# A change to a kernel

A Trainium2 kernel in raw Bass. Each change is traced through the code before it is run; then its result is given, and at the end why.

## The inputs

The reference program's inputs, by name, type and shape:

~~~text
L0_attn_a_x: float32 [16, 512, 128]
L0_attn_a_Wqk: float32 [128, 256]
L0_attn_a_bqk: float32 [256]
L0_attn_a_Wv: float32 [128, 128]
L0_attn_a_bv: float32 [128]
L0_attn_a_Wn: float32 [128, 16]
L0_attn_a_bn: float32 [16]
L0_attn_a_Wo: float32 [128, 128]
L0_attn_a_bo: float32 [128]
L0_attn_b_wq: float32 [128, 128]
L0_attn_b_bq: float32 [128]
L0_attn_b_wk: float32 [128, 128]
L0_attn_b_bk: float32 [128]
L0_attn_b_wv: float32 [128, 128]
L0_attn_b_bv: float32 [128]
L0_attn_b_wo: float32 [128, 128]
L0_attn_b_bo: float32 [128]
L0_ffn_router_w: float32 [128, 16]
L0_ffn_gate_w: float32 [16, 128, 128]
L0_ffn_up_w: float32 [16, 128, 128]
L0_ffn_down_w: float32 [16, 128, 128]
~~~

## The kernel

This version passes the check below. Parts that the changes do not touch are left out, as marked.

~~~python
from contextlib import ExitStack
import concourse.bass as bass
from concourse import mybir
F32 = mybir.dt.float32
BF16 = mybir.dt.bfloat16
I32 = mybir.dt.int32
U32 = mybir.dt.uint32
ALU = mybir.AluOpType
ACT = mybir.ActivationFunctionType
AX = mybir.AxisListType
P = 128
D = 128
# ... lines 13 to 16 left out
E = 16
K = 2
B = 16
SEQ = 512
TB = SEQ // P
# ... lines 22 to 26 left out
SPAN = K * CAP + UR
# ... lines 28 to 36 left out
DUMMY = E * SPAN
UNSENT = DUMMY + UR
# ... lines 39 to 46 left out
LOWEST = -3.0e38
SLOTU = 8
EPS = 1e-5
# ... lines 50 to 55 stand in the diff
        def sb(name, shape, dt=F32):
            return ctx.enter_context(nc.sbuf_tensor(name, shape, dt))
        def pb(name):
# ... lines 59 to 61 left out
        dispA = nc.dram_tensor("dispA", [DUMMY + UR, D], F32).ap()
        dispB = nc.dram_tensor("dispB", [DUMMY + UR, D], F32).ap()
# ... lines 64 to 68 left out
        sent_at = sb("sent", [P, NT * K])
        expt = sb("expt", [P, NT * K])
        slots = sb("slots", [P, NT * K], I32)
# ... lines 72 to 93 left out
        before = sb("before", [P, P], BF16)
# ... lines 95 to 108 left out
        kbase = sb("kbase", [P, TB, K])
        st = sb("st", [P, 2 * TB, 6])
        mv = sb("mv", [P, 2 * TB, 2])
# ... lines 112 to 124 stand in the diff
        lexp = sb("lexp", [P, TB, E])
        lsum = sb("lsum", [P, TB])
        linv = sb("linv", [P, TB])
# ... lines 128 to 142 left out
        sli = [sb(f"sli{h}", [P, TB * K], I32) for h in range(2)]
        slg = [sb(f"slg{h}", [P, TB * K], I32) for h in range(2)]
# ... lines 145 to 171 left out
        tableA = sb("tableA", [1, 2 * UNITS], I32)
        tableB = sb("tableB", [1, 2 * UNITS], I32)
        table = (tableA, tableB)
        tails = sb("tails", [1, E], I32)
# ... lines 176 to 213 left out
        names = ("w_in w_in2 vm_zero consts1 consts2 consts3 headof_done qbias_done ms0 ms1 wnr x_in0 x_in1 bias_added " + " ".join(f"{k}_{n}" for k in ("att", "ffn") for n in "xn_ready tp_done xT_ready".split()) + " stats moments rs rstd_ready "
# ... lines 215 to 217 left out
                 "w_ready sent0 sent1 counts_done tb table_done tables zeroed stored_all "
                 "xe_in0 xe_in1 xe_tp xeT_ready unit_w_ready gu_done silu_done hid_done y_done y_ready xe_in2 xe_in3 y_out0 y_out1 "
                 "slg_ready got0 got1 comb0 combined "
# ... lines 221 to 227 stand in the diff
            return bass.ds(b * TB, TB)
        x_b = w["x"].rearrange("b (t p) d -> b p t d", p=P)
        out_b = out.rearrange("b (t p) d -> b p t d", p=P)
        WLOADS = 20
        def settle(eng):
            eng.sem_inc(s["settled"], 1)
        AHEAD = 16
        def each_batch(eng, body):
# ... lines 236 to 241 left out
            body(B - 1, B // 2 - 1, 1, next=False, fetch=False)
        def each_batch_b(eng, body):
# ... lines 244 to 249 left out
            body(B - 1, B // 2 - 1, 1, next=False, fetch=False)
        def each_four(eng, body):
            body(0, 0, 0, 0, last=False, before=False)
            body(1, 0, 1, 1, before=False)
            for i in range(B // 4 - 1):
                for k in range(4):
# ... lines 256 to 261 stand in the diff
                row = eng.value_load(tails[0:1, e:e + 1], min_val=0, max_val=DUMMY - UR)
                eng.dma_start(disp[seg % 2][bass.ds(row, UR), :].rearrange("(p a) d -> p (a d)", a=UT),
                              zeros[:, :]).then_inc(s["zeroed"], 16)
# ... lines 265 to 273 left out
        def _(sp):
            for h in range(2):
                sp.sem_inc(s[f"y_out{h}"], AHEAD)
# ... lines 277 to 308 left out
            for area in disp:
                sp.dma_start(area[DUMMY:DUMMY + UR, :].rearrange("(p a) d -> p (a d)", a=UT), zeros[:, :]).then_inc(s["zeroed"], 16)
# ... lines 311 to 316 left out
            def load(seg, g):
# ... lines 318 to 320 left out
                rows = nc.values_load_multi_w_load_instructions(
                    table[seg % 2][0:1, g * GU:g * GU + GU], engines=[mybir.EngineType.SP], min_val=0, max_val=DUMMY)[1]
# ... lines 323 to 325 left out
            def begin(seg):
# ... lines 327 to 331 left out
                for h in range(2):
                    sp.wait_ge(s[f"sent{h}"], 16 * TB * K * END[seg] // 2)
# ... lines 334 to 360 left out
            for i in range(B):
                sp.wait_ge(s["combined"], i + 1 + B)
                sp.dma_start(out_b[i], xs[:, tiles_of(i), :]).then_inc(s["x_out"], 16)
# ... lines 364 to 370 stand in the diff
            pool.memset(zeros[:, :], 0.0).then_inc(s["consts1"], 1)
            pool.memset(block8[:, :], 1.0)
            pool.memset(causal[:, :], 1.0)
            pool.memset(before[:, :], 1.0)
            pool.memset(headrow[:, :, :], 0.0)
            pool.memset(headpos[:, :, :], 0.0)
# ... lines 377 to 382 stand in the diff
            pool.wait_ge(s["ms0"], K)
            pool.affine_select(out=ident[:, :], in_=ident[:, :], compare_op=ALU.not_equal, fill=1.0, base=0,
                               pattern=[[-1, P]], channel_multiplier=1)
# ... lines 386 to 408 left out
            def send(g, i, h):
                pool.wait_ge(s["slots_ready"], g + 1)
                area = disp[second(g)]
                if g == HALFB:
                    pool.wait_ge(s["zeroed"], 16 * (4 + E))
                for j in range(TB):
# ... lines 415 to 425 stand in the diff
                    pool.wait_ge(s["past_done"], nth_second(g) + 1)
                    pool.tensor_scalar(keep[:, :, :], past_cap[:, :, :], 0.0, None, ALU.is_lt)
                else:
                    pool.tensor_scalar(keep[:, :, :], rank[:, :, :], float(CAP), None, ALU.is_lt)
                pool.tensor_tensor(soff[:, :, :], rank[:, :, :], ksign[:, :, :], ALU.mult).then_inc(s["soff_done"], 1)
                pool.wait_ge(s["sbase_done"], g + 1)
                pool.wait_ge(s["soff_done"], g + 1)
                pool.tensor_tensor(sgo[:, :, :], sbase[:, :, :], soff[:, :, :], ALU.add).then_inc(s["sgo_done"], 1)
                pool.tensor_tensor(wts[:, cols].rearrange("p (t k) -> p t k", k=K), topw[:, :, :], keep[:, :, :], ALU.mult)
                pool.wait_ge(s["sgo_done"], g + 1)
                pool.tensor_tensor(sval[:, :, :], sgo[:, :, :], keep[:, :, :], ALU.mult).then_inc(s["sval_done"], 1)
                pool.tensor_copy(expt[:, cols].rearrange("p (t k) -> p t k", k=K), topf[:, :, :])
                pool.wait_ge(s["sval_done"], g + 1)
                pool.tensor_scalar(sli[h][:, :].rearrange("p (t k) -> p t k", k=K), sval[:, :, :], float(UNSENT), None,
# ... lines 440 to 448 stand in the diff
                for j in range(TB * K):
                    pool.indirect_dma_start(
                        out=yg[h][:, j, :], out_offset=None, in_=ybuf[second(g)],
                        in_offset=bass.IndirectOffsetOnAxis(ap=slg[h][:, j:j + 1], axis=0),
                    ).then_inc(s[f"got{h}"], 16)
            def add_bias(b, g, row):
                pool.wait_ge(s["att_xn_ready"], g + 1)
                xb = xs[:, tiles_of(b), :]
                pool.tensor_tensor(xb, xb, row[:, :].unsqueeze(1).to_broadcast([P, TB, D]), ALU.add).then_inc(s["bias_added"], 1)
# ... lines 458 to 477 left out
            def attention_a(b, u, h, last=True, next=True, fetch=True, before=True):
# ... lines 479 to 481 left out
                add_bias(b, b, a_bo)
                if not next:
                    for g in range(NX):
# ... lines 485 to 499 stand in the diff
            def stored(seg):
                for h in range(2):
                    pool.wait_ge(s[f"y_out{h}"], AHEAD + 16 * (seg + 1) * GRP // 2)
            for g in range(NX):
                copies(1, g)
# ... lines 505 to 512 stand in the diff
            def key_differences(n, k):
                pool.wait_ge(s["bkT_ready"], n + 1)
# ... lines 515 to 520 stand in the diff
                pool.wait_ge(s[kind + "_scaled"], n - B + 1)
                pool.tensor_tensor(dst[:, :, :], dst[:, :, :], nmr[:, at].unsqueeze(2).to_broadcast([P, TB, D]),
                                   ALU.add).then_inc(s[kind + "_xn_ready"], 1)
            def body(b, u, h, x, last=True, next=True, fetch_=True, before=True):
                if not next:
# ... lines 526 to 533 left out
                if next:
                    key_differences(b + 1, 1 - h)
                add_bias(b, b + B, b_bo)
# ... lines 537 to 555 stand in the diff
                copies(3, g)
            stored(2)
            fetch(B, 0)
# ... lines 559 to 564 left out
        def _(act):
# ... lines 566 to 569 left out
            act.wait_ge(s["wnr"], 2)
            def turned(n, kind, dst, src=bank[0]):
                act.wait_ge(s[kind + "_tp_done"], n + 1)
# ... lines 573 to 580 stand in the diff
                                          scale=rstd[:, at:at + 1])
                last.then_inc(s[kind + "_xn_ready"], 1)
            def route_exp(g):
# ... lines 584 to 599 left out
            def attention_a(b, u, h, last=True, next=True, fetch=True, before=True):
# ... lines 601 to 604 left out
                if next:
                    turned(b + 1, "att", xnT, bank[3])
                    log_scale(b + 1)
# ... lines 608 to 614 stand in the diff
            apply_norm(0, 0, xna, "att", 0, 0)
            turned(0, "att", xnT, bank[3])
            log_scale(0)
            keys_turns(0, 0)
            apply_norm(1, 1, xna, "att", 0, 1)
# ... lines 620 to 622 left out
            def experts(seg, pieces=None):
# ... lines 624 to 639 left out
                for g in range(G):
# ... lines 641 to 643 left out
                    if 2 <= g < G - 2:
                        copies(g + 2, weights_of(mybir.EngineType.Activation, seg, g + 2, 1))
                    if pieces:
# ... lines 647 to 653 stand in the diff
                    route_exp(B - 1)
            act.wait_ge(s["w_in2"], 16 * 11)
            experts(0, chain_a)
# ... lines 657 to 687 left out
            def body(b, u, h, x, last=True, next=True, fetch=True, before=True):
                for n in range(PAIRS):
# ... lines 690 to 692 left out
                    if before and n == 5:
                        turned(b - 2 + B, "ffn", xfT)
                    if next and n == 7:
# ... lines 696 to 698 left out
                    if next and 9 <= n < 13:
# ... lines 700 to 704 left out
                    if next and n == 18:
# ... lines 706 to 725 left out
            def pieces(g):
                if g == 0:
                    largest(B - 1)
                if g == 1:
                    turned(2 * B - 2, "ffn", xfT)
# ... lines 731 to 739 left out
                if g == 12:
                    turned(2 * B - 1, "ffn", xfT)
# ... lines 742 to 746 left out
        def _(dve):
            dve.sem_inc(s["y_ready"], 1)
            dve.sem_inc(s["rk_done"], 1)
            dve.wait_ge(s["consts2"], 1)
            dve.tensor_reduce(headof[:, :], headpos[:, :, :], AX.X, ALU.add).then_inc(s["headof_done"], 1)
            dve.wait_ge(s["headof_done"], 1)
            dve.tensor_reduce(inturn[:, :], headof[:, :].rearrange("p (g j) -> p j g", j=GH), AX.X,
                              ALU.add).then_inc(s["consts3"], 1)
            dve.wait_ge(s["consts3"], 1)
            dve.wait_ge(s["w_in"], 16 * 13)
            def batch_stats(q, b):
                for j in range(TB):
                    last = dve.bn_stats(st[:, q * TB + j, :], xs[:, b * TB + j, :])
                return last
            def row_stats(call, batches):
                for q, b in enumerate(batches):
                    last = batch_stats(q, b)
# ... lines 764 to 809 stand in the diff
                dve.tensor_reduce(lmax[:, :], lg, AX.X, ALU.max).then_inc(s["lmax_done"], 1)
                dve.wait_ge(s["lmax_done"], g + 1)
                dve.tensor_tensor(lsub[:, :, :], lg, lmax[:, :].unsqueeze(2).to_broadcast([P, TB, E]),
                                  ALU.subtract).then_inc(s["lsub_done"], 1)
            def route_best(g):
# ... lines 815 to 818 left out
                dve.tensor_reduce(lsum[:, :], lexp[:, :, :], AX.X, ALU.add).then_inc(s["lsum_done"], 1)
# ... lines 820 to 824 left out
            def route_choice(g):
# ... lines 826 to 832 left out
                dve.tensor_tensor(topw[:, :, :], top8[:, :, 0:K], linv[:, :].unsqueeze(2).to_broadcast([P, TB, K]), ALU.mult)
# ... lines 834 to 838 left out
            def route_counts(g):
                dve.wait_ge(s["oneh_done"], g + 1)
                dve.tensor_reduce(ohnew[:, :], oneh[:, :, :, :].rearrange("p t k e -> p (k e) t"), AX.X,
                                  ALU.add).then_inc(s["ohnew_done"], 1)
                dve.scalar_tensor_tensor(out=sbase[:, :, :], in0=topf[:, :, :], scalar=float(SPAN), in1=kbase[:, :, :],
                                         op0=ALU.mult, op1=ALU.add).then_inc(s["sbase_done"], 1)
                if second(g):
                    dve.tensor_tensor(leftoh[:, :, :].rearrange("p (t k) e -> p t k e", k=K), oneh[:, :, :, :],
                                      capleft[:, :, :].unsqueeze(1).to_broadcast([P, TB, K, E]), ALU.mult).then_inc(s["lefts"], 1)
                    dve.wait_ge(s["lefts"], 2 * nth_second(g) + 1)
                    dve.tensor_reduce(left[:, :, :].rearrange("p t k -> p (t k)"), leftoh[:, :, :], AX.X,
                                      ALU.add).then_inc(s["lefts"], 1)
# ... lines 851 to 855 left out
            def route_ranks(g, at):
                dve.wait_ge(s["rank_done"], g + 1)
                dve.tensor_tensor(rkoh[:, :, :], at[:, P:2 * P].rearrange("p (t e) -> p t e", e=E),
                                  oneh[:, :, :, :].rearrange("p t k e -> p (t k) e"), ALU.mult).then_inc(s["rkoh_done"], 1)
                dve.wait_ge(s["ohnew_done"], g + 1)
                dve.tensor_tensor(ohsum[:, :], ohsum[:, :], ohnew[:, :], ALU.add).then_inc(s["ohsum_done"], 1)
                dve.wait_ge(s["rkoh_done"], g + 1)
                dve.tensor_reduce(rank[:, :, :].rearrange("p t k -> p (t k)"), rkoh[:, :, :], AX.X, ALU.add).then_inc(s["rk_done"], 1)
            dve.wait_ge(s["w_in"], 16 * 13)
            def scaled_q(b, h):
                dve.wait_ge(s["einv_ready"], b + 1)
                dve.wait_ge(s["q_done"], b + 1)
                dve.scalar_tensor_tensor(out=qTs[h][:, :], in0=bank[0][:, :], scalar=cols[:, 0:1], in1=einv[:, :],
                                         op0=ALU.add, op1=ALU.mult).then_inc(s["qT_ready"], 1)
            def k_and_v(b, h, half):
                dve.wait_ge(s["kv_done"], 2 * b + half + 1)
                dve.tensor_tensor(toks[h][:, 2 * half:2 * half + 2, :], bank[3][:, :].rearrange("p (t n) -> p t n", t=2),
                                  a_kvb[:, :].unsqueeze(1).to_broadcast([P, 2, 2 * D]), ALU.add).then_inc(s["tok_ready"], 1)
            def masked_scores(b, n, first):
# ... lines 875 to 877 left out
                dve.tensor_tensor(pT[n % (2 * NG)][:, :, :], bank[4 + n % 4].rearrange("p (j t) -> p j t", j=GH),
                                  causal[:, :].unsqueeze(1).to_broadcast([P, GH, P]), ALU.mult).then_inc(s["pT_ready"], 1)
            def masked_state(b, c):
                dve.wait_ge(s["state_done"], b * (TB - 1) + c + 1)
                dve.tensor_tensor(stm[c][:, :].rearrange("p (h d) -> p h d", h=H),
                                  bank[2][:, 0:D].rearrange("p (h d) -> p h d", h=H),
                                  headof[:, :].unsqueeze(2).to_broadcast([P, H, DH]), ALU.mult).then_inc(s["stm_ready"], 1)
            def residual_a(b):
# ... lines 886 to 888 left out
                dve.tensor_tensor(xb, xb, bank[0][:, :].rearrange("p (t d) -> p t d", t=TB), ALU.add).then_inc(s["x1_ready"], 1)
                dve.wait_ge(s["x1_ready"], b + 1)
            def attention_a(b, u, h, last=True, next=True, fetch=True, before=True):
                call = b + 2
                W = TB * (int(last) + int(fetch))
                if fetch:
                    dve.wait_ge(s[f"x_in{h}"], 16 * (u + 2))
                    fresh = batch_stats(int(last), b + 2)
                    if not last:
                        fresh.then_inc(s["stats"], 1)
                for g in range(NG):
                    masked_scores(b, g, not last)
                if before:
# ... lines 902 to 910 left out
                if last:
                    residual_a(b - 1)
                if before:
                    route_choice(b - 2)
                    route_counts(b - 2)
                if last:
                    batch_stats(0, b - 1).then_inc(s["stats"], 1)
                if before:
                    route_ranks(b - 2, bank[0])
                for g in range(NG):
                    masked_scores(b, 2 * NG + g, not last)
# ... lines 922 to 930 stand in the diff
                    masked_scores(b, 3 * NG + g, not last)
                masked_state(b, 2)
                if next:
# ... lines 934 to 944 left out
            def table_counts(seg, at):
# ... lines 946 to 949 left out
                else:
                    link(dve.tensor_scalar(cnt[:, :, :], new, float(CAP), None, ALU.min))
                dve.memset(ohsum[:, :], 0.0)
                dve.tensor_tensor(tailf[:, :], ebase[:, :], cnt[:, 1, :], ALU.add)
                link(dve.tensor_tensor(ntok[:, :], cnt[:, 0, :], cnt[:, 1, :], ALU.add))
                if seg % 2 == 0:
                    dve.tensor_scalar(capleft[:, :, :], cnt[:, :, :], -1.0, float(CAP), ALU.mult, ALU.add)
# ... lines 957 to 959 left out
            def table_starts(seg):
                rowof = rowofs[seg % 2]
                tc = unitcol[:, 0:1].to_broadcast([P, E])
                link(dve.tensor_reduce(ntile[:, :], over[:, :, :], AX.X, ALU.add))
                link(dve.tensor_tensor_scan(tend[:, :], ones[:, 0:E], ntile[:, :], 0.0, ALU.mult, ALU.add))
# ... lines 965 to 967 left out
                link(dve.scalar_tensor_tensor(out=rowof[:, :], in0=tstart[:, :], scalar=float(-UR), in1=ebase[:, :],
                                              op0=ALU.mult, op1=ALU.add))
            def table_rows(seg):
                rowof = rowofs[seg % 2]
                dve.tensor_tensor(here[:, :], reached[:, :], past[:, :], ALU.subtract)
                dve.tensor_reduce(texp[:, :], past[:, :], AX.X, ALU.add)
                link(dve.tensor_tensor(rowof[:, :], rowof[:, :], cnt[:, 0, :], ALU.subtract))
                dve.tensor_reduce(hsum[:, :], here[:, :], AX.X, ALU.add)
                dve.tensor_scalar(texpc[:, :], texp[:, :], float(E - 1), None, ALU.min)
                dve.tensor_scalar(tlin[:, :], unitcol[:, :], float(UR), float(-DUMMY), ALU.mult, ALU.add)
                link(dve.tensor_tensor(toff[:, :], here[:, :], rowof[:, :], ALU.mult))
                dve.tensor_reduce(toffs[:, :], toff[:, :], AX.X, ALU.add)
                link(dve.tensor_tensor(tlin2[:, :], tlin[:, :], hsum[:, :], ALU.mult))
                link(dve.scalar_tensor_tensor(out=trow[:, :], in0=tlin2[:, :], scalar=float(DUMMY), in1=toffs[:, :],
                                              op0=ALU.add, op1=ALU.add))
# ... lines 983 to 985 left out
            def table_slots(seg, part=range(3)):
# ... lines 987 to 993 left out
                if 1 in part:
                    link(dve.tensor_tensor(whose[:, 0:n, :], whose[:, 0:n, :], rowof[:, :].unsqueeze(1).to_broadcast([P, n, E]),
                                           ALU.mult))
                if 2 in part:
                    dve.tensor_scalar(kept[:, cols], sent_at[:, cols], float(DUMMY), None, ALU.is_lt)
                    link(dve.tensor_reduce(shift[:, cols], whose[:, 0:n, :], AX.X, ALU.add))
                    link(dve.scalar_tensor_tensor(out=shift[:, cols], in0=sent_at[:, cols], scalar=float(-ZROW),
                                                  in1=shift[:, cols], op0=ALU.add, op1=ALU.subtract))
                    link(dve.tensor_tensor(shift[:, cols], shift[:, cols], kept[:, cols], ALU.mult))
                    link(dve.tensor_scalar(slots[:, cols], shift[:, cols], float(ZROW), None, ALU.add))
            dve.wait_ge(s["x_in0"], 16)
            norm(0, 0)
# ... lines 1006 to 1009 left out
            norm(1, 1)
            each_batch_b(dve, attention_a)
            def experts(seg, pieces=None):
                base, G = seg * GRP, GRP
                def hidden(g):
                    h = g % 2
                    dve.wait_ge(s["silu_done"], g + 1 + base)
                    dve.tensor_tensor(hid[h][:, :, :].rearrange("p j n -> p (j n)"), sg[h][:, :, :].rearrange("p j n -> p (j n)"),
                                      bank[4 + 2 * h][:, :], ALU.mult).then_inc(s["hid_done"], 1)
# ... lines 1019 to 1032 left out
            def add_choice(b, h, k, done, tiles=range(TB)):
                for j in tiles:
                    xb = xs[:, b * TB + j, :]
                    last = dve.scalar_tensor_tensor(out=xb, in0=yg[h][:, K * j + k, :],
                                                    scalar=wts[:, bass.ds((b * TB + j) * K + k, 1)], in1=xb,
                                                    op0=ALU.mult, op1=ALU.add)
# ... lines 1039 to 1043 left out
            def add_second(b, h):
                dve.wait_ge(s["comb0"], b + 1)
                add_choice(b, h, 1, s["combined"])
            def chain_a(g):
                b = B - 1
                if g == 0:
                    residual_a(b)
                    batch_stats(0, b).then_inc(s["stats"], 1)
                    route_best(b - 1)
                    route_which(b - 1)
# ... lines 1054 to 1063 stand in the diff
                    route_max(b, bank[0])
                if g == 6:
                    route_best(b)
# ... lines 1067 to 1081 left out
                if g == 15:
# ... lines 1083 to 1085 left out
                    dve.tensor_scalar(qbias[:, :], inturn[:, :], cols[:, 3:4], None, ALU.mult).then_inc(s["qbias_done"], 1)
                    dve.tensor_scalar(vbias[:, :], block8[:, :], cols[:, 6:7], None, ALU.mult).then_inc(s["vbias_done"], 1)
                if 16 <= g < 19:
                    table_slots(1, (g - 16,))
            def start_b(g):
                if g in (5, 10):
                    add_first(g // 5 - 1, g // 5 - 1)
                if g in (6, 11):
# ... lines 1094 to 1113 stand in the diff
                t, j, a = n // (H // 2), n % (H // 2) // 2, n % 2
                for q in range(2):
                    dve.wait_ge(s["relu_done"], 2 * (b * PAIRS + n) + q + 1)
                    head = (2 * a + q) * GH + j
                    dve.tensor_tensor_reduce(out=rel[n % RING][:, q, :], in0=pair[n % RING][:, q, 0:HALF], in1=rel[n % RING][:, q, :],
                                             scale=1.0, scalar=LOWEST, op0=ALU.add, op1=ALU.max,
                                             accum_out=smax[h][:, t, head:head + 1]).then_inc(s["bmax_done"], 1)
            def top_queries(b):
# ... lines 1122 to 1128 left out
                dve.tensor_tensor(idg[:, :, :], headrow[:, :, :], m8f[:, :].unsqueeze(1).to_broadcast([H, H, SLOTU]),
                                  ALU.mult).then_inc(s["idg_done"], 1)
# ... lines 1131 to 1135 left out
            def selected_q(b):
                dve.wait_ge(s["qsel_done"], b + 1)
                dve.scalar_tensor_tensor(out=qsel[:, :].rearrange("p (h u) -> p h u", h=H),
                                         in0=bank[1][:, 0:P].rearrange("p (h u) -> p h u", h=H), scalar=cols[:, 3:4],
                                         in1=headof[:, :].unsqueeze(2).to_broadcast([P, H, SLOTU]), op0=ALU.add,
                                         op1=ALU.mult).then_inc(s["qsel_ready"], 1)
            def selected_max(b):
# ... lines 1143 to 1145 left out
                dve.tensor_scalar(aneg[:, :], amax[:, :], -SCALE, None, ALU.mult).then_inc(s["aneg_done"], 1)
            def context(b):
                dve.wait_ge(s["aexp_done"], b + 1)
                dve.reciprocal(ainv[:, :], asum[:, :]).then_inc(s["ainv_done"], 1)
                dve.wait_ge(s["cx_done"], b + 1)
                dve.tensor_tensor(cxm[:, :], bank[1][:, 0:P], block8[:, :], ALU.mult).then_inc(s["cx_ready"], 1)
            def context_out(b):
                dve.wait_ge(s["cw_done"], b + 1)
                dve.wait_ge(s["ainv_done"], b + 1)
                dve.scalar_tensor_tensor(out=cwo[:, :], in0=bank[1][:, 0:D], scalar=ainv[:, 0:1], in1=voutb[:, :],
                                         op0=ALU.mult, op1=ALU.add).then_inc(s["cw_ready"], 1)
            def residual(b):
                dve.wait_ge(s["bias_added"], b + B + 1)
                dve.wait_ge(s["bo_done"], b + 1)
                xb = xs[:, tiles_of(b), :]
                dve.tensor_tensor(xb, xb, bank[1][:, :].rearrange("p (t d) -> p t d", t=TB), ALU.add).then_inc(s["x1_ready"], 1)
                dve.wait_ge(s["x1_ready"], b + B + 1)
# ... lines 1163 to 1170 stand in the diff
                        table_counts(2, bank[0])
                    if b == MID + 2 and n == 1:
                        table_starts(2)
# ... lines 1174 to 1204 left out
                        fetched_stats(b, n == 24)
                    if fetch and n == 26:
                        fetched_aggregates(b)
                    if last and n == 27:
# ... lines 1209 to 1232 stand in the diff
                    dve.wait_ge(s["combined"], b + 3)
                for j in ((2, 3) if second else (0, 1)):
                    last = dve.bn_stats(st[:, q + j, :], xs[:, (b + 2) * TB + j, :])
                if second:
                    last.then_inc(s["stats2" if b else "stats"], 1)
            def fetched_aggregates(b):
                q = TB * (b > 0)
                if b:
# ... lines 1241 to 1246 stand in the diff
                    last.then_inc(s["moments"], 1)
            each_four(dve, body)
            def pieces(g):
# ... lines 1250 to 1263 left out
                if g == 7:
                    context(b)
                if g == 8:
# ... lines 1267 to 1275 stand in the diff
                    route_max(b + B, bank[1])
                if g == 14:
                    route_top(b + B)
# ... lines 1279 to 1290 left out
            def add_all(b, parts=range(2)):
                h = b % 2
                if 0 in parts:
                    dve.wait_ge(s[f"got{h}"], ((B + b) // 2 + 1) * 16 * TB * K)
                    add_choice(b, h, 0, s["comb0"], range(TB))
                if 1 in parts:
# ... lines 1297 to 1311 left out
        def _(pe):
            def turn(n, kind, src, dst=bank[0]):
                pe.wait_ge(s[kind + "_xn_ready"], n + 1)
                for j in range(TB):
                    last = pe.transpose(dst[:, j * P:(j + 1) * P], src[:, j, :], ident[:, :])
                last.then_inc(s[kind + "_tp_done"], 1)
# ... lines 1318 to 1389 left out
            def attention_a(b, u, h, last=True, next=True, fetch=True, before=True):
# ... lines 1391 to 1396 left out
                if next:
                    turn(b + 1, "att", xna, bank[3])
# ... lines 1399 to 1412 left out
                if next:
# ... lines 1414 to 1420 left out
                if next:
# ... lines 1422 to 1429 left out
                if next:
                    project_kv(b + 1, 0)
                values(b, h, 2)
                if next:
                    project_kv(b + 1, 1)
                if last:
                    if next:
# ... lines 1437 to 1443 stand in the diff
                pe.matmul(at[:, 0:K * E], onesb[:, :], ohsum[:, :], start=True, stop=True).then_inc(s["counts_done"], 1)
            def table_rows(seg, at):
                pe.wait_ge(s["tb"], (11, 22, 45, 62)[seg])
# ... lines 1447 to 1449 left out
            turn(0, "att", xna, bank[3])
# ... lines 1451 to 1498 left out
            def chain_a(g):
# ... lines 1500 to 1502 left out
                    out_a(b)
                if g == 2:
                    pe.wait_ge(s["x1_ready"], B)
# ... lines 1506 to 1512 stand in the diff
                    pe.wait_ge(s["lsub_done"], B)
                    ranks(b, bank[0])
                if g == 9:
# ... lines 1516 to 1569 left out
            def context_out(b):
                pe.wait_ge(s["cx_ready"], b + 1)
                pe.matmul(bank[1][:, 0:D], cxm[:, :], b_wo[:, :], start=True, stop=True).then_inc(s["cw_done"], 1)
            def scatter_context(b):
                pe.wait_ge(s["selrow_done"], b + 1)
                pe.wait_ge(s["cw_ready"], b + 1)
                for t in range(TB):
                    last = pe.matmul(bank[1][:, t * D:(t + 1) * D], sel[:, t * P:(t + 1) * P], cwo[:, :], start=True, stop=True)
                last.then_inc(s["bo_done"], 1)
            def body(b, u, h, x, last=True, next=True, fetch=True, before=True):
                pe.wait_ge(s["bkT_ready"], b + 1)
                pe.wait_ge(s["kdiff_done"], b + 1)
                for n in range(PAIRS):
                    scores(b, h, n, not last)
                    if last and n == 3:
# ... lines 1585 to 1587 left out
                            pe.wait_ge(s["tables"], 5)
                        if b == MID + 3:
                            pe.wait_ge(s["tables"], 6)
# ... lines 1591 to 1597 stand in the diff
                        if before:
                            pe.wait_ge(s["ffn_xT_ready"], b + B - 1)
                        elif last:
                            pe.wait_ge(s["mTs_done"], b)
                        turn(b + 1 + B, "att", xnb[(x + 1) % 4])
# ... lines 1603 to 1606 left out
                    if next and n == 9:
# ... lines 1608 to 1614 left out
                    if next and n == 17:
# ... lines 1616 to 1618 left out
                    if before and n == 21:
                        if next:
# ... lines 1621 to 1638 left out
            def start_b(g):
# ... lines 1640 to 1642 left out
                if g == 12:
                    turn(B, "att", xnb[0])
# ... lines 1645 to 1651 left out
            def pieces(g):
                b = B - 1
                if g == 0:
                    pe.wait_ge(s["rk_done"], 2 * B - 1)
                    turn_largest(b, 1)
# ... lines 1657 to 1663 stand in the diff
                if g == 3:
                    select_q(b)
                if g == 4:
# ... lines 1667 to 1674 left out
                if g == 8:
                    context_out(b)
                if g == 9:
# ... lines 1678 to 1684 stand in the diff
                if g == 15:
                    ranks(b + B, bank[1])
                if g == 16:
# ... lines 1688 to 1699 left out
def kernel(**inputs):
# ... lines 1701 to 1708 left out
    w = {n: nc.dram_tensor("in_" + n, a.shape, mybir.dt.from_np(a.dtype), kind="ExternalInput").ap() for n, a in arrays.items()}
    out = nc.dram_tensor("out", (B, SEQ, D), F32, kind="ExternalOutput").ap()
# ... lines 1711 to 1713 left out
~~~

## The check

Each version is built for the chip and then run in the instruction-level simulator with its race detector on. The run must end, and the outputs must be finite and agree with the reference within bounds. A version can fail by a data race, a semaphore race, a deadlock, NaN or inf, wrong values, a read of memory that it has not written, or a refusal by the build. The simulator fills memory that was never written with NaN and refuses most reads of bytes that still belong to an earlier tile. The race detector takes semaphore waits and drains, with what follows from them, as order. Queue order serves between TensorE's matmuls and transposes, except in the row-tile case below; on another engine it does not order a compute instruction's write after an earlier compute instruction's read, whatever the distance. It also counts as data races, when nothing orders them, two engines on one PSUM bank and 32-partition quadrant, reads included; two matmuls from different row tiles of one tiling mode into one bank and quadrant; and two Pool instructions in which different Q7 cores both read or both write the same 16 partitions, the cores being counted from each operand's start partition. A wait on an engine's compute instruction covers its earlier compute instructions. Most reads of SBUF or PSUM bytes last written under another tensor's name are refused, padding included.

## Change 1, to the kernel above

~~~diff
--- before.py
+++ after.py
@@ -50,6 +50,7 @@
 SCALE = float(DH) ** -0.5
 CALLS = B + 3
 LNMAX = -(-K * CAP // UR)
+NF = 3
 def build(nc, w, out):
     ctx = ExitStack()
     with ctx:
@@ -112,13 +113,10 @@
         rstd = sb("rstd", [P, 2 * TB])
         nmr = sb("nmr", [P, 2 * TB])
         lnv = sb("lnv", [P, 2 * TB])
-        lnh = sb("lnh", [P, 2 * TB])
-        lny = [sb(f"lny{h}", [P, 2 * TB]) for h in range(2)]
-        lnt = sb("lnt", [P, 2 * TB])
-        lnu = sb("lnu", [P, 2 * TB])
+        mhalf = sb("mhalf", [P, 2 * TB])
         xna = sb("xna", [P, TB, D])
         xnT = sb("xnT", [P, SEQ])
-        xnf = [sb(f"xnf{h}", [P, TB, D]) for h in range(2)]
+        xnf = [sb(f"xnf{r}", [P, TB, D]) for r in range(NF)]
         xfT = sb("xfT", [P, SEQ])
         lmax = sb("lmax", [P, TB])
         lsub = sb("lsub", [P, TB, E])
@@ -221,7 +219,7 @@
                  "n_done q_done k_done kv_done einv_ready qT_ready turns_ready kT_ready lefts past_done stats2 unit_w_act tok_ready vm_ready pv_done sc_done pT_ready state_done stm_ready ctxT_ready o_done "
                  "bproj_done qm_ready bkT_ready selrow_done xsel_done att_scaled ffn_scaled xselq_ready xctx_done xctx_ready bsc_done relu_done bmax_done kdiff_done vbias_done vout_done voutb_done mT_done mTs_done m8_done m8i_done m8f_done idg_done "
                  "idx_done idc_done sel_done qsel_done qsel_ready att_done amax_done aneg_done aexp_done aeT_done aeT_ready cx_done cx_ready "
-                 "cw_done ainv_done cw_ready bo_done x_out settled xnf_free fetched")
+                 "cw_done ainv_done cw_ready bo_done x_out settled fetched")
         s = {n: sem(n) for n in names.split()}
         block = ctx.enter_context(nc.Block())
         def tiles_of(b):
@@ -256,6 +254,8 @@
                     body(4 * i + 2 + k, 2 * i + 1 + k // 2, k % 2, (2 + k) % 4)
             body(B - 2, B // 2 - 1, 0, 2, fetch=False)
             body(B - 1, B // 2 - 1, 1, 3, next=False, fetch=False)
+        def norm_width(b):
+            return TB * ((b > 0) + (b + 2 < B))
         def clear_tails(eng, seg, experts):
             eng.wait_ge(s["tables"], 2 * seg + 1)
             for e in experts:
@@ -364,7 +364,6 @@
             sp.wait_ge(s["x_out"], 16 * B)
         @block.gpsimd
         def _(pool):
-            pool.sem_inc(s["xnf_free"], 2)
             pool.memset(ident[:, :], 0.0)
             pool.memset(ones[:, :], 1.0)
             pool.memset(onesb[:, :], 1.0)
@@ -377,6 +376,7 @@
             pool.memset(ohsum[:, :], 0.0)
             pool.memset(vmyg[:, :], 0.0).then_inc(s["vm_zero"], 1)
             pool.memset(m8f[:, :], -1.0)
+            pool.memset(mhalf[:, :], -0.5)
             for k in range(K):
                 pool.memset(ksign[:, :, k], 2.0 * k - 1.0)
                 pool.memset(kbase[:, :, k], float(CAP - 1 + k - UNSENT)).then_inc(s["ms0"], 1)
@@ -415,11 +415,13 @@
                     for k in range(K):
                         pool.indirect_dma_start(
                             out=area, out_offset=bass.IndirectOffsetOnAxis(ap=sli[h][:, K * j + k:K * j + k + 1], axis=0),
-                            in_=xnf[h][:, j, :], in_offset=None, bounds_check=DUMMY - 1, oob_is_err=False,
+                            in_=xnf[g % NF][:, j, :], in_offset=None, bounds_check=DUMMY - 1, oob_is_err=False,
                         ).then_inc(s[f"sent{h}"], 16)
             def places(b, g, h):
                 cols = slice(b * TB * K, (b + 1) * TB * K)
                 pool.wait_ge(s["rk_done"], g + 2)
+                if g >= 2:
+                    pool.wait_ge(s[f"sent{h}"], 16 * TB * K * (g // 2))
                 if second(g):
                     pool.wait_ge(s["lefts"], 2 * nth_second(g) + 2)
                     pool.tensor_tensor(past_cap[:, :, :], rank[:, :, :], left[:, :, :], ALU.subtract).then_inc(s["past_done"], 1)
@@ -440,9 +442,19 @@
                                    ALU.add).then_inc(s["slots_ready"], 1)
                 pool.tensor_scalar(sent_at[:, cols].rearrange("p (t k) -> p t k", k=K), sval[:, :, :], float(UNSENT), None,
                                    ALU.add).then_inc(s["w_ready"], 1)
-            def sent(i, h):
-                pool.wait_ge(s[f"sent{h}"], (i + 1) * 16 * TB * K)
-                pool.sem_inc(s["xnf_free"], 1)
+            def norm_scale(call, W):
+                pool.wait_ge(s["moments"], call + 1)
+                if call < CALLS:
+                    pool.wait_ge(s["att_xn_ready"], min(call, B))
+                    pool.wait_ge(s["ffn_xn_ready"], max(call - 3, 0))
+                else:
+                    pool.wait_ge(s["ffn_xn_ready"], B)
+                pool.tensor_scalar(lnv[:, 0:W], mv[:, 0:W, 1], EPS, None, ALU.add).then_inc(s["rs"], 1)
+                pool.wait_ge(s["rs"], 2 * call + 1)
+                pool.tensor_tensor(rstd[:, 0:W], lnv[:, 0:W], mhalf[:, 0:W], ALU.pow).then_inc(s["rs"], 1)
+                pool.wait_ge(s["rs"], 2 * call + 2)
+                pool.scalar_tensor_tensor(out=nmr[:, 0:W], in0=mv[:, 0:W, 0], scalar=-1.0, in1=rstd[:, 0:W],
+                                          op0=ALU.mult, op1=ALU.mult).then_inc(s["rstd_ready"], 1)
             def fetch(g, h):
                 pool.wait_ge(s["slg_ready"], g + 1)
                 settle(pool)
@@ -485,15 +497,17 @@
                         copies(0, g)
                 if b >= 3:
                     send(b - 3, (b - 3) // 2, 1 - h)
-                    sent((b - 3) // 2, 1 - h)
+                norm_scale(b + 2, norm_width(b))
                 if before:
                     places(b - 2, b - 2, h)
+            norm_scale(0, TB)
             pool.wait_ge(s["vm_zero"], 1)
             for c in range(TB):
                 masked_v(0, 0, c, True)
+            norm_scale(1, TB)
             each_batch_b(pool, attention_a)
             send(B - 3, B // 2 - 2, 1)
-            sent(B // 2 - 2, 1)
+            norm_scale(B + 2, TB)
             for h in range(2):
                 places(B - 2 + h, B - 2 + h, h)
                 send(B - 2 + h, B // 2 - 1, h)
@@ -505,8 +519,6 @@
             stored(0)
             fetch(0, 0)
             fetch(1, 1)
-            for h in range(2):
-                sent(B // 2 - 1, h)
             def selected_rows(b):
                 pool.wait_ge(s["idc_done"], b + 1)
                 pool.tensor_scalar(sel[:, :], tokrow[:, :], idc[:, 0:1], None, ALU.is_equal).then_inc(s["selrow_done"], 1)
@@ -515,6 +527,8 @@
                 pool.tensor_tensor(kTs[k][:, SEQ:], kTs[k][:, 0:HALF], kTs[k][:, HALF:SEQ], ALU.subtract).then_inc(s["kdiff_done"], 1)
             def normed(b, n, dst, kind, q, call):
                 pool.wait_ge(s["rstd_ready"], call + 1)
+                if kind == "ffn":
+                    pool.wait_ge(s[f"sent{(n - NF) % 2}"], 16 * TB * K * ((n - NF) // 2 + 1))
                 at = slice(q * TB, q * TB + TB)
                 pool.tensor_tensor(dst[:, :, :], xs[:, tiles_of(b), :], rstd[:, at].unsqueeze(2).to_broadcast([P, TB, D]),
                                    ALU.mult).then_inc(s[kind + "_scaled"], 1)
@@ -537,19 +551,22 @@
                 if before:
                     places(b - 2, b - 2 + B, h)
                     send(b - 2 + B, u - 1 + B // 2, h)
-                    sent(u - 1 + B // 2, h)
+                norm_scale(b + 2 + CALLS, norm_width(b))
                 if last:
-                    normed(b - 1, b - 1 + B, xnf[1 - h], "ffn", 0, b + 2 + CALLS)
+                    normed(b - 1, b - 1 + B, xnf[(b - 1 + B) % NF], "ffn", 0, b + 2 + CALLS)
                 if fetch_:
                     normed(b + 2, b + 2 + B, xnb[(x + 2) % 4], "att", int(last), b + 2 + CALLS)
+            norm_scale(CALLS, TB)
             normed(0, B, xnb[0], "att", 0, CALLS)
+            norm_scale(CALLS + 1, TB)
             normed(1, B + 1, xnb[1], "att", 0, CALLS + 1)
             key_differences(0, 0)
             each_four(pool, lambda b, u, h, x, last=True, next=True, fetch=True, before=True: body(b, u, h, x, last, next, fetch, before))
             selected_rows(B - 1)
             places(B - 2, 2 * B - 2, 0)
             send(2 * B - 2, B - 1, 0)
-            normed(B - 1, 2 * B - 1, xnf[1], "ffn", 0, B + 2 + CALLS)
+            norm_scale(B + 2 + CALLS, TB)
+            normed(B - 1, 2 * B - 1, xnf[(2 * B - 1) % NF], "ffn", 0, B + 2 + CALLS)
             places(B - 1, 2 * B - 1, 1)
             send(2 * B - 1, B - 1, 1)
             for g in range(NX):
@@ -573,8 +590,8 @@
                 act.activation(dst[:, :], src[:, :], ACT.Copy).then_inc(s[kind + "_xT_ready"], 1)
             def apply_norm(b, n, dst, kind, q, call):
                 act.wait_ge(s["rstd_ready"], call + 1)
-                if kind == "ffn":
-                    act.wait_ge(s["xnf_free"], n + 1)
+                if kind == "ffn" and n >= NF:
+                    act.wait_ge(s[f"sent{(n - NF) % 2}"], 16 * TB * K * ((n - NF) // 2 + 1))
                 for j in range(TB):
                     at = q * TB + j
                     last = act.activation(dst[:, j, :], xs[:, b * TB + j, :], ACT.Identity, bias=nmr[:, at:at + 1],
@@ -608,7 +625,7 @@
                 if next:
                     keys_turns(b + 1, 1 - h)
                 if last:
-                    apply_norm(b - 1, b - 1, xnf[1 - h], "ffn", 0, b + 2)
+                    apply_norm(b - 1, b - 1, xnf[(b - 1) % NF], "ffn", 0, b + 2)
                     turned(b - 1, "ffn", xfT)
                 if fetch:
                     apply_norm(b + 2, b + 2, xna, "att", int(last), b + 2)
@@ -647,7 +664,7 @@
                         pieces(g)
             def chain_a(g):
                 if g == 3:
-                    apply_norm(B - 1, B - 1, xnf[1], "ffn", 0, B + 2)
+                    apply_norm(B - 1, B - 1, xnf[(B - 1) % NF], "ffn", 0, B + 2)
                 if g == 4:
                     turned(B - 1, "ffn", xfT)
                 if g == 5:
@@ -764,46 +781,14 @@
                 last.then_inc(s["stats"], 1)
             def row_aggregates(call, W):
                 dve.wait_ge(s["stats"], call + 1)
+                if call:
+                    dve.wait_ge(s["rstd_ready"], call)
                 for j in range(W):
                     last = dve.bn_aggr(mv[:, j, :], st[:, j, :])
                 last.then_inc(s["moments"], 1)
-            def row_moments(call, W):
-                row_aggregates(call, W)
-                first_guess(call, W)
-            def first_guess(call, W):
-                dve.wait_ge(s["moments"], call + 1)
-                dve.tensor_scalar(lnv[:, 0:W], mv[:, 0:W, 1], EPS, None, ALU.add).then_inc(s["rs"], 1)
-                dve.tensor_scalar(lnh[:, 0:W], mv[:, 0:W, 1], EPS, -0.5, ALU.add, ALU.mult)
-                dve.wait_ge(s["rs"], call * 11 + 1)
-                dve.tensor_scalar(lny[0][:, 0:W].bitcast(I32), lnv[:, 0:W].bitcast(I32), -0.5, float(0x5f3759df),
-                                  ALU.mult, ALU.add).then_inc(s["rs"], 1)
-            def newton(call, W, steps):
-                for r in steps:
-                    y, z = lny[r % 2], (lny[1 - r % 2] if r < 2 else rstd)
-                    dve.wait_ge(s["rs"], call * 11 + 2 + 3 * r)
-                    dve.tensor_tensor(lnt[:, 0:W], y[:, 0:W], y[:, 0:W], ALU.mult).then_inc(s["rs"], 1)
-                    dve.wait_ge(s["rs"], call * 11 + 3 + 3 * r)
-                    dve.tensor_tensor(lnu[:, 0:W], lnt[:, 0:W], lnh[:, 0:W], ALU.mult).then_inc(s["rs"], 1)
-                    dve.wait_ge(s["rs"], call * 11 + 4 + 3 * r)
-                    dve.scalar_tensor_tensor(out=z[:, 0:W], in0=lnu[:, 0:W], scalar=1.5, in1=y[:, 0:W],
-                                             op0=ALU.add, op1=ALU.mult).then_inc(s["rs"], 1)
-            def row_shift(call, W):
-                dve.wait_ge(s["rs"], call * 11 + 11)
-                dve.scalar_tensor_tensor(out=nmr[:, 0:W], in0=mv[:, 0:W, 0], scalar=-1.0, in1=rstd[:, 0:W],
-                                         op0=ALU.mult, op1=ALU.mult).then_inc(s["rstd_ready"], 1)
-            def norm(call, *batches, parts=range(5)):
-                W = len(batches) * TB
-                if 0 in parts:
-                    row_stats(call, batches)
-                if 1 in parts:
-                    row_moments(call, W)
-                if 2 in parts:
-                    newton(call, W, (0,))
-                if 3 in parts:
-                    newton(call, W, (1,))
-                if 4 in parts:
-                    newton(call, W, (2,))
-                    row_shift(call, W)
+            def norm(call, *batches):
+                row_stats(call, batches)
+                row_aggregates(call, len(batches) * TB)
             def route_max(g, at):
                 lg = at[:, 0:TB * E].rearrange("p (t e) -> p t e", e=E)
                 dve.wait_ge(s["logits_done"], g + 1)
@@ -922,9 +907,7 @@
                 masked_state(b, 1)
                 if next:
                     scaled_q(b + 1, 1 - h)
-                row_moments(call, W)
-                newton(call, W, range(3))
-                row_shift(call, W)
+                row_aggregates(call, W)
                 if next:
                     k_and_v(b + 1, 1 - h, 0)
                 for g in range(NG):
@@ -1054,10 +1037,7 @@
                 if g == 1:
                     route_choice(b - 1)
                     route_counts(b - 1)
-                    row_moments(B + 2, TB)
-                if g == 2:
-                    newton(B + 2, TB, range(3))
-                    row_shift(B + 2, TB)
+                    row_aggregates(B + 2, TB)
                 if g == 3:
                     route_ranks(b - 1, bank[0])
                 if g == 5:
@@ -1094,20 +1074,11 @@
                     add_second(g // 5 - 1, g // 5 - 1)
                 if g == 7:
                     dve.wait_ge(s["combined"], 1)
-                    norm(CALLS, 0, parts=range(2))
-                if g == 8:
-                    norm(CALLS, 0, parts=range(2, 4))
-                if g == 9:
-                    norm(CALLS, 0, parts=(4,))
+                    norm(CALLS, 0)
                 if g == 12:
                     dve.wait_ge(s["voutb_done"], 1)
                     dve.wait_ge(s["combined"], 2)
-                    norm(CALLS + 1, 1, parts=range(2))
-                if g == 13:
-                    norm(CALLS + 1, 1, parts=range(2, 4))
-                if g == 14:
-                    dve.wait_ge(s["att_xn_ready"], B + 1)
-                    norm(CALLS + 1, 1, parts=(4,))
+                    norm(CALLS + 1, 1)
             experts(0, chain_a)
             experts(1, start_b)
             def largest(b, h, n):
@@ -1163,8 +1134,6 @@
             def body(b, u, h, x, last=True, next=True, fetch=True, before=True):
                 for n in range(PAIRS):
                     largest(b, h, n)
-                    if last and n == 0:
-                        last_newton(b - 1)
                     if fetch and n == 1:
                         indices(b + 2, h)
                     if b == MID + 1 and n == 30:
@@ -1209,24 +1178,8 @@
                         residual(b - 1)
                     if last and n == 28:
                         batch_stats(0, b - 1).then_inc(s["stats"], 1)
-                    if n == 29:
-                        call = b + 2 + CALLS
-                        if last:
-                            row_aggregates(call, TB)
-                        first_guess(call, norm_width(b))
-                    if n in (30, 31):
-                        newton(b + 2 + CALLS, norm_width(b), (n - 30,))
-                if not next:
-                    last_newton(b)
-            def norm_width(b):
-                return TB * ((b > 0) + (b + 2 < B))
-            def last_newton(b):
-                if b + 1 < B:
-                    dve.wait_ge(s["att_xn_ready"], min(b + B + 2, 2 * B))
-                if b > 1:
-                    dve.wait_ge(s["ffn_xn_ready"], b + B - 1)
-                newton(b + 2 + CALLS, norm_width(b), (2,))
-                row_shift(b + 2 + CALLS, norm_width(b))
+                    if last and n == 29:
+                        row_aggregates(b + 2 + CALLS, TB)
             def fetched_stats(b, second):
                 q = TB * (b > 0)
                 if not second:
@@ -1241,6 +1194,7 @@
                     dve.wait_ge(s["stats2"], b)
                 else:
                     dve.wait_ge(s["stats"], CALLS + 3)
+                dve.wait_ge(s["rstd_ready"], b + 2 + CALLS)
                 for j in range(TB):
                     last = dve.bn_aggr(mv[:, q + j, :], st[:, q + j, :])
                 if not b:
@@ -1267,9 +1221,7 @@
                     context_out(b)
                 if g == 9:
                     residual(b)
-                    norm(B + 2 + CALLS, b, parts=range(2))
-                if g == 10:
-                    norm(B + 2 + CALLS, b, parts=range(2, 5))
+                    norm(B + 2 + CALLS, b)
                 if 11 <= g < 14:
                     table_slots(2, (g - 11,))
                 if g == 13:
@@ -1437,7 +1389,7 @@
                         pe.wait_ge(s["qT_ready"], b + 2)
                     else:
                         pe.wait_ge(s["rk_done"], b)
-                    turn(b - 1, "ffn", xnf[1 - h])
+                    turn(b - 1, "ffn", xnf[(b - 1) % NF])
                     logits(b - 1, bank[0])
             def counts(seg, at):
                 pe.wait_ge(s["ohsum_done"], END[seg])
@@ -1506,7 +1458,7 @@
                     ranks(b - 1, bank[0])
                 if g == 4:
                     pe.wait_ge(s["rk_done"], B)
-                    turn(b, "ffn", xnf[1])
+                    turn(b, "ffn", xnf[b % NF])
                 if g == 5:
                     logits(b, bank[0])
                 if g == 8:
@@ -1591,7 +1543,7 @@
                         turn_largest(b - 1, 1 - h)
                     if before and n == 5:
                         pe.wait_ge(s["mTs_done"], b)
-                        turn(b - 2 + B, "ffn", xnf[h])
+                        turn(b - 2 + B, "ffn", xnf[(b - 2 + B) % NF])
                     if before and n == 7:
                         logits(b - 2 + B, bank[1])
                     if next and n == 7:
@@ -1657,7 +1609,7 @@
                 if g == 1:
                     spread_indices(b)
                     pe.wait_ge(s["mTs_done"], b + 1)
-                    turn(b - 1 + B, "ffn", xnf[0])
+                    turn(b - 1 + B, "ffn", xnf[(b - 1 + B) % NF])
                 if g == 2:
                     select_x(b, xnb[3])
                     logits(b - 1 + B, bank[0])
@@ -1678,7 +1630,7 @@
                     scatter_context(b)
                 if g == 12:
                     pe.wait_ge(s["rk_done"], 2 * B)
-                    turn(b + B, "ffn", xnf[1])
+                    turn(b + B, "ffn", xnf[(b + B) % NF])
                 if g == 13:
                     pe.wait_ge(s["x1_ready"], 2 * B)
                     logits(b + B, bank[1])
~~~

### Trace

1. Hunks in order.
   - `NF = 3`.
   - `lnh/lny/lnt/lnu` go, `mhalf` comes, and `xnf` has three buffers.
   - Semaphore `xnf_free` goes.
   - `norm_width` moves up.
   - Pool loses its `sem_inc(xnf_free, 2)` and gains the `mhalf` memset.
   - `send` reads `xnf[g % NF]`.
   - `places` waits on `sent{h}`.
   - `sent()` is replaced by `norm_scale` (`lnv`, `rstd`, `nmr`, semaphores `rs`, `rstd_ready`).
   - Pool calls `norm_scale` in both phases, and `normed` waits on `sent`.
   - ACT `apply_norm` waits on `sent`.
   - DVE loses the guess, the Newton steps and the shift. `row_aggregates` and `fetched_aggregates` wait on `rstd_ready`.
   - PE `turn` sources are re-indexed by `% NF`.

2. Ring `xnf`. ACT writes n = b-1 into `xnf[n % 3]`; the previous occupant is n-3. For n = 3 the wait is `sent0 >= 128*(0//2+1) = 128`, which is send(0). For n = 9 the occupant is 6 and the wait is `sent0 >= 512`, the fourth even send. For n = 15 the occupant is 12 and the wait is `sent0 >= 896`, the seventh. PE's `turn` of n-3 is covered because ACT's earlier `turned(n-3, "ffn")` waited on `ffn_tp_done`. In the second phase Pool writes n = 16 into `xnf[1]`, occupant 13, and waits `sent1 >= 896`. The last is n = 31, also `xnf[1]`, occupant 28, with `sent0 >= 128*15`. The PE indices `(b - 2 + B) % NF`, `(b - 1 + B) % NF` and `(b + B) % NF` name the same buffers.

3. Can increments of different sends meet one `sent` wait? The Trainium skill's DMA page warns that two in-flight DMAs on one semaphore can fill each other's count. Send g follows `places` g on Pool, and `places` now waits `sent{h} >= 128*(g//2)`. Send g-2 has therefore landed before send g is issued. That line also guards the overwrite of `sli[h]` that the removed `sent()` used to guard. At g = 16 it asks for 1024 on `sent0`, which is send(14). The counts hold.

4. Counting `norm_scale`. Calls 0 and 1 come before the loop, b+2 for b = 0..15 gives 2..17, and then 18 = B+2. The second phase has 19, 20, 21..36 and 37. Each adds two to `rs`, so `rs >= 2*call+1` and `2*call+2` match the running total. `rstd_ready` rises once per call.

5. Can the new waits close a cycle? At b, Pool's `norm_scale(b+2)` needs `moments >= b+3`, from DVE in step b. DVE's `row_aggregates` there needs `rstd_ready >= b+2`, from Pool in step b-1. Pool's `norm_scale(b+2)` also needs `att_xn_ready >= min(b+2, B)` and `ffn_xn_ready >= b-1`, both from ACT by step b-1. `places(b-2)` stands after `norm_scale`, while DVE's `route_ranks(b-2)` needs only the previous `places`. No cycle shows in the printed lines.

6. `rstd` and `nmr` being overwritten. In the first phase the readers are ACT: call c waits for `att_xn_ready >= c` and `ffn_xn_ready >= c-3`, exactly call c-1's readers. In the second phase the reader is Pool's own `normed`. The wait `rs >= 2*call+1` is on the newly issued `lnv` instruction, and it covers Pool's earlier instructions, `normed` included, before `rstd` and `nmr` are written. Between calls, `lnv` is protected by the previous `2*call+2` wait.

7. New operands. `mhalf` is filled before the `ms0` increments, and `pool.wait_ge(s["ms0"], K)` orders its later read. All operands are SBUF, as Pool requires. The Trainium skill does not say whether Pool takes `ALU.pow` in `tensor_tensor`, or `scalar_tensor_tensor`. That remains a lesser doubt. SBUF changes by one added `xnf` buffer of 2 KiB per partition, less four net small tiles.

8. Waits removed from DVE. `first_guess` began with `dve.wait_ge(s["moments"], call + 1)`, a wait for DVE's own `bn_aggr`. That wait and the `rs` waits also ordered later writes of `st` after the reads of `st` by `bn_aggr`. Each later writer of `st` therefore needs another wait after the reads.

9. `mv` first: `row_aggregates` waits `rstd_ready >= call` before writing, so Pool's previous reads are finished. In the second phase `fetched_aggregates` waits `rstd_ready >= b+2+CALLS` likewise.

10. `st` in the prologue. `norm(0, 0)` reads `st[:, 0..3]`, and `norm(1, 1)` writes them after left-out lines 1006 to 1009. Batch 0's `scaled_q` and `k_and_v` have no other evident place; if they stand there, their `q_done` follows from `rstd_ready`, hence from `moments >= 1`. The deciding lines are not shown, so nothing is rested on this.

11. `st` at the first loop trip. `norm(1, 1)` now ends in `row_aggregates(1, 4)`, whose waits `stats >= 2` and `rstd_ready >= 1` come before four `bn_aggr(mv[:, j, :], st[:, j, :])`, j = 0..3. The next printed line is `each_batch_b(dve, attention_a)`. At b = 0 there is no batch -1, so `last` is false. The code then runs `dve.wait_ge(s["x_in0"], 32)` and `batch_stats(int(last), b + 2)`, so q = 0, writing `st[:, 0..3]`: the bytes just read.

12. Does `x_in0 >= 32` imply that the reads finished? It is the arrival of batch 2 in `xs`, in rows of its own (8..11), and no printed line makes that load depend on `moments >= 2`. `rstd_ready >= 1` belongs to call 0. `rstd_ready >= 2`, which reaches call 1, is in `row_aggregates(2)`, after the write. On DVE, queue order does not order a write after an earlier read at any distance. Before the change, `moments >= 2` stood exactly here. This pair is unordered.

13. Other trips. At b = 1 the fresh block goes to `st[:, 4..7]`, which no earlier call has read. For b >= 2, two `k_and_v` halves through bank 3 lie between the read and the write. `batch_stats(0, b-1)` follows `residual_a`, whose `x1_ready` wait is on DVE itself. In the second phase `residual` does the same before n = 28, and the `pair`/`rel` rings cycle before `fetched_stats`. The gap is at b = 0.

14. Weighing. The ring, the counts and the Pool chain hold. The `st` overwrite at the first `attention_a` lost the printed waits that ordered it, on every schedule and early in the run. An unseen gate on the batch 2 load, or a build refusal of the Pool operators, could change the result, but neither is shown. The forecast is a data race on `st`, between `bn_aggr` of call 1 and `bn_stats` of call 2.

Verdict before the run: it fails with a data race (chance of passing: 12 in 100).

### Result

The version was refused by the build.

~~~text
ValueError: I-3775: Engine Pool is invalid for TensorScalarPtr instruction. Must be DVE. A scalar_tensor_tensor runs only on the Vector engine (DVE), and the compiler refuses the program. Use nc.vector.scalar_tensor_tensor
  line 1663, in kernel: build(nc, w, out)
  line 365, in build: @block.gpsimd
  line 503, in _: norm_scale(0, TB)
  line 456, in norm_scale: pool.scalar_tensor_tensor(out=nmr[:, 0:W], in0=mv[:, 0:W, 0], scalar=-1.0, in1=rstd[:, 0:W],
~~~

## Trying a fix

Step 7 left this only as a doubt. The message comes from `norm_scale(0, TB)`, the first call: `scalar_tensor_tensor` is refused on Pool and must be on DVE. The change moved that line there from DVE's `row_shift`. The preceding Pool `tensor_tensor` with `ALU.pow` was not the line refused. A repair that keeps this step on Pool can form minus mean times `rstd` from Pool operations already in use. Negating the mean after `rs >= 2*call+1` keeps earlier readers of `nmr` ahead of its write; `rs >= 2*call+2` then covers the negation and the power, so no count changes. No other printed Pool line uses the refused operation. The patch also closes the gap of steps 11 and 12, where deleting `first_guess` removed `moments >= 2` before `st[:, 0..3]` is rewritten.

~~~diff
--- before.py
+++ after.py
@@ -452,8 +452,8 @@
                 pool.tensor_scalar(lnv[:, 0:W], mv[:, 0:W, 1], EPS, None, ALU.add).then_inc(s["rs"], 1)
                 pool.wait_ge(s["rs"], 2 * call + 1)
+                pool.tensor_scalar(nmr[:, 0:W], mv[:, 0:W, 0], -1.0, None, ALU.mult)
                 pool.tensor_tensor(rstd[:, 0:W], lnv[:, 0:W], mhalf[:, 0:W], ALU.pow).then_inc(s["rs"], 1)
                 pool.wait_ge(s["rs"], 2 * call + 2)
-                pool.scalar_tensor_tensor(out=nmr[:, 0:W], in0=mv[:, 0:W, 0], scalar=-1.0, in1=rstd[:, 0:W],
-                                          op0=ALU.mult, op1=ALU.mult).then_inc(s["rstd_ready"], 1)
+                pool.tensor_tensor(nmr[:, 0:W], nmr[:, 0:W], rstd[:, 0:W], ALU.mult).then_inc(s["rstd_ready"], 1)
             def fetch(g, h):
                 pool.wait_ge(s["slg_ready"], g + 1)
@@ -992,4 +992,5 @@
             dve.wait_ge(s["x_in1"], 16)
             norm(1, 1)
+            dve.wait_ge(s["moments"], 2)
             each_batch_b(dve, attention_a)
             def experts(seg, pieces=None):
~~~

Only `tensor_scalar` and `tensor_tensor` remain in `norm_scale`, and `rs` still rises twice per call. The negation reads `mv` before `rstd_ready` releases DVE to rewrite it. The wait for `moments >= 2` is met by `norm(1, 1)` itself, so it cannot deadlock. The remaining risks are `ALU.pow` on Pool, which may be refused later in the build, and an ordering in left-out lines that rested on a removed DVE wait. These leave passing somewhat more likely than failing. Chance of passing: 66 in 100.

The patched version passed the check.

The pass shows that the build and the simulator take `tensor_scalar` and `tensor_tensor` on Pool here, `ALU.pow` included; the patched version was not run on a chip. The patch cures the refusal: the norm stays on Pool, with one fused instruction split in two. The added wait for `moments >= 2` restores an order that `first_guess` gave, before batch 2's statistics. No run tested it alone, so its need is not proven.

## Why change 1 failed

The rule that decides the case is the build's: a `scalar_tensor_tensor` is an instruction of the Vector engine (DVE) alone. Before the change `row_shift` issued it on `dve`, which kept these lines legal. The refusal came while the program was being built, so no wait or buffer order came into play.

On a chip. The build refuses this version, so no program exists and nothing reaches a chip.

The trace in hindsight. Step 7 met the line and passed on: "That remains a lesser doubt." Step 14 then ranked a race above a refusal, although a refusal comes before any simulation. The printed code gave a strong hint: every other `scalar_tensor_tensor` shown is issued on `dve`, while `places` on Pool forms `sgo` and `sval` in separate `tensor_tensor` steps. That does not prove the rule, but it was reason to weigh this new Pool instruction more heavily.

Steps 11 to 13 found the lost `moments` wait before `st` is rewritten. The refused build never reached that pair, and the patched version orders it, so no run shows whether it would have raced. Step 13 confined it to b = 0; the pass is consistent with that, since the patched version adds no wait for the later trips.

To carry over. When an instruction moves to another engine, first check that the new engine takes that instruction form at all; `scalar_tensor_tensor` is DVE only.
